# A change to a kernel

A Trainium2 kernel in Tile. Each change is traced through the code before it is run; then its result is given, and at the end why.

## The inputs

The reference program's inputs, by name, type and shape:

~~~text
x: float32 [4096, 512]
adj: float32 [4096, 4096]
L0_gnn_W: float32 [512, 512]
L0_gnn_b: float32 [512]
L0_gnn_src_proj: float32 [1, 8, 64]
L0_gnn_trg_proj: float32 [1, 8, 64]
L1_gnn_Wks: float32 [8, 512, 64]
L1_gnn_Wqs: float32 [8, 512, 64]
L1_gnn_Wvs: float32 [8, 512, 64]
L1_gnn_Wo: float32 [8, 64, 512]
~~~

## The kernel

This version passes the check below. Parts that the changes do not touch are left out, as marked.

~~~python
from collections import deque
from contextlib import ExitStack
import concourse.bass as bass
import concourse.tile as tile
from concourse import mybir
from concourse._compat import with_exitstack
from concourse.masks import make_identity
F32 = mybir.dt.float32
F32R = mybir.dt.float32r
BF16 = mybir.dt.bfloat16
I32 = mybir.dt.int32
AF = mybir.ActivationFunctionType
ALU = mybir.AluOpType
AX = mybir.AxisListType
PSUM = bass.MemoryType.PSUM
DRAM = bass.MemoryType.DRAM
P = 128
EPS = 1e-5
SLOPE = 0.01
BIG = 1e16
# ... lines 21 to 24 left out
class Background:
    def __init__(self):
        self.queue = deque()
    def add(self, gen):
        self.queue.append(gen)
    def step(self):
        while self.queue:
            try:
                next(self.queue[0])
                return
            except StopIteration:
                self.queue.popleft()
    def drain(self):
        while self.queue:
            self.step()
class Later:
# ... lines 41 to 43 left out
    def add(self, lag, fn, *args):
        self.due.append((self.now + lag, fn, args))
    def step(self):
        self.now += 1
        while self.due and self.due[0][0] <= self.now:
            _, fn, args = self.due.popleft()
            fn(*args)
    def flush(self):
        while self.due:
            _, fn, args = self.due.popleft()
            fn(*args)
# ... lines 55 to 69 left out
):
    nc = tc.nc
    N, DM = x.shape
    H, D = src_proj.shape[1:]
    HD = H * D
    NB = N // P
    KC = DM // P
    HC = HD // P
    W = 512
    RB = W // P
    NW = N // W
    GC = 8
    NG = NB // GC
    RPT = P // H
    assert DM == 512 and HD == 512 and D == 64 and N % 2048 == 0
    const = ctx.enter_context(tc.tile_pool(name="const", bufs=1))
    dram = ctx.enter_context(tc.tile_pool(name="dram", bufs=1, space=DRAM))
    ident = const.tile([P, P], F32, name="ident")
# ... lines 88 to 96 left out
    for i in range(2):
        nc.gpsimd.memset(headb[i * D : (i + 1) * D, i * 16 : (i + 1) * 16], 1.0)
# ... lines 99 to 101 left out
    nc.gpsimd.memset(nbound, -BOUND1)
    d1_d = dram.tile([P, NB, HD], F32, name="d1_d")
    v0_d = dram.tile([HC, P, NB, 2 * D], F32, name="v0_d")
    s_d = dram.tile([NB, P, H], F32, name="s_d")
    t_d = dram.tile([NB * H, P], F32, name="t_d")
    r_d = dram.tile([NB * H, P], F32, name="r_d")
    den_d = dram.tile([2, 4, W], F32, name="den_d")
# ... lines 109 to 117 stand in the diff
    kn = stat.tile([P, NW], F32, name="kn")
    qn = stat.tile([P, NW], F32, name="qn")
    flags = stat.tile([P, 2], I32, name="flags")
    def normed(pool, xt, n):
        mv = pool.tile([P, n, 2], F32, name="mv")
        for j in range(n):
            stats = pool.tile([P, 6], F32, name="stats")
            nc.vector.bn_stats(stats, xt[:, j, :])
            nc.vector.bn_aggr(mv[:, j, :], stats)
        rstd = pool.tile([P, n], F32, name="rstd")
        nc.scalar.activation(rstd, mv[:, :, 1], AF.Sqrt, bias=eps)
        nc.vector.reciprocal(rstd, rstd)
        def block(j):
            t = pool.tile([P, DM], F32, name="hn", bufs=2)
            nc.vector.tensor_scalar(t, xt[:, j, :], mv[:, j, 0:1], rstd[:, j : j + 1], ALU.subtract, ALU.mult)
            return t
        return block
    def rows_of(ap, nb):
        return ap[bass.ts(nb, W), :].rearrange("(r p) d -> p r d", p=P)
    def load_amax(nb, pool):
        for r in range(RB):
            part = pool.tile([P, N // 1024], F32, name="mxp")
            for q in range(N // 1024):
                a = pool.tile([P, 1024], F32, name="mxa")
                nc.sync.dma_start(a, adj[bass.ts(nb * RB + r, P), bass.ts(q, 1024)])
# ... lines 143 to 184 stand in the diff
                    nc.tensor.transpose(tp[:, bass.ts(kc, P)], hn[:, bass.ts(kc, P)], ident)
                hT = pw.tile([P, DM], F32, name="hT")
                nc.scalar.activation(hT, tp, AF.Relu)
                mp = psm.tile([P, HD], F32, name="mp")
                for kc in range(KC):
                    nc.tensor.matmul(
                        mp, lhsT=hT[:, bass.ts(kc, P)], rhs=wt[:, kc, :],
# ... lines 192 to 209 stand in the diff
                d1.rearrange("p r (h d) -> p (r h) d", d=D),
                wexp[:, blk, :].rearrange("p r h -> p (r h)").unsqueeze(2).to_broadcast([P, RB * H, D]),
            )
            for c in range(HC):
                nc.sync.dma_start(v0_d[c][:, blk, :], vs[:, :, bass.ts(c, 2 * D)])
        bg.drain()
        ext = pc.tile([P, P], F32, name="ext")
        nc.gpsimd.memset(ext, 0.0)
        by_head = trg.rearrange("p rb h -> p h rb")
        nc.vector.tensor_reduce(ext[:, 0:H], by_head, AX.X, ALU.max)
        nc.vector.tensor_reduce(ext[:, H : 2 * H], by_head, AX.X, ALU.min)
        nc.vector.tensor_scalar_mul(ext[:, H : 2 * H], ext[:, H : 2 * H], -1.0)
        tp = pst.tile([P, 512], F32, tag="tp", name="etp")
        nc.tensor.transpose(tp[:, :P], ext, ident)
        ecol = pc.tile([P, 1], F32, name="ecol")
        nc.vector.tensor_reduce(ecol, tp[:, :P], AX.X, ALU.max)
        ediag = pc.tile([P, P], F32, name="ediag")
        nc.vector.tensor_scalar_mul(ediag, ident, ecol)
        tp = pst.tile([P, 512], F32, tag="tp", name="ebp")
# ... lines 229 to 243 left out
        nc.scalar.activation(wratio, td, AF.Exp, scale=SLOPE)
        tmax = tb[:, :H].unsqueeze(1).to_broadcast([P, NB, H])
        tn = pc.tile([P, NB, H], F32, name="tn")
        nc.vector.tensor_sub(tn, trg, tmax)
        nc.scalar.activation(gexp, tn, AF.Exp, scale=1.0 - SLOPE)
        un = pc.tile([P, NB, H], F32, name="un")
        nc.vector.tensor_add(un, src, tmax)
        nc.vector.tensor_scalar_max(un, un, 0.0)
        rexp = pc.tile([P, NB, H], F32, name="rexp")
        nc.scalar.activation(rexp, un, AF.Exp, scale=SLOPE - 1.0)
        for rows, dst in ((rexp, r_d), (trg, t_d)):
            flat = rows.rearrange("p rb h -> p (rb h)")
            for k in range(NB // RPT):
                tp = pst.tile([P, 512], F32, tag="tp", name="ttp")
                nc.tensor.transpose(tp[:, :P], flat[:, bass.ts(k, P)], ident)
                tt = pw.tile([P, P], F32, name="tt")
                nc.vector.tensor_copy(tt, tp[:, :P])
                nc.sync.dma_start(dst[bass.ts(k, P), :], tt)
        nc.sync.dma_start(s_d.rearrange("rb p h -> p rb h"), src)
    def projections(nb, x1t, pw, pwt, ph, ptp, pmm):
        nc.sync.dma_start(rows_of(x1_d, nb), x1t)
        blk = slice(nb * RB, (nb + 1) * RB)
        f = pw.tile([P, RB], F32, name="f")
        nc.vector.tensor_scalar(f, amax[:, blk], 1.0, None, ALU.is_le)
        fd = pw.tile([P, RB, P], BF16, name="fd")
        for r in range(RB):
            nc.vector.tensor_scalar_mul(fd[:, r, :], identb, f[:, r : r + 1])
        mp = pmm.tile([P, W], F32, tag="mm", name="mpf")
        nc.tensor.matmul(mp, lhsT=onesb, rhs=fd.rearrange("p r n -> p (r n)"), start=True, stop=True)
        fb = pw.tile([P, W], F32, name="fb")
        nc.scalar.copy(fb, mp)
        hns = normed(pw, x1t, RB)
        yield
        hT = ph.tile([P, KC, W], F32, name="hT1")
        for j in range(RB):
            tp = ptp.tile([P, 512], F32, tag="tp", name="h1tp")
            hn = hns(j)
            for kc in range(KC):
# ... lines 282 to 297 stand in the diff
                mp = pmm.tile([P, W], F32, tag="mm", name="mpk")
                for kc in range(KC):
                    nc.tensor.matmul(
                        mp, lhsT=wt[:, kc, bass.ts(c, P)], rhs=hT[:, kc, :],
# ... lines 302 to 332 stand in the diff
                r = 32 * c
                nc.tensor.matmul(
                    np_[r : r + 32, :], lhsT=headb, rhs=sq[:, c, :], start=True, stop=True, tile_position=(0, r)
                )
# ... lines 337 to 343 stand in the diff
            mp = pmm.tile([P, W], F32, tag="mm", name="mpv")
            for kc in range(KC):
                nc.tensor.matmul(
                    mp, lhsT=hT[:, kc, bass.ts(j, P)], rhs=wt[:, kc, :],
                    start=(kc == 0), stop=(kc == KC - 1),
                )
            vst = pw.tile([P, HD], F32, name="vst", bufs=2)
            nc.scalar.copy(vst, mp)
            nc.sync.dma_start(v1_d[:, g, :, c0 + j, :].rearrange("c p d -> p c d"), vst.rearrange("p (c d) -> p c d", c=HC))
            yield
    def reciprocals(pool, dsb, slot):
# ... lines 355 to 362 left out
        rb = pool.tile([P, W], F32, name="rb")
        for i in range(2):
            nc.sync.dma_start(rb[i * D : (i + 1) * D, :], rec[i].partition_broadcast(D))
        return rb
    def layer0():
        with ExitStack() as s:
            pat = s.enter_context(tc.tile_pool(name="f0a", bufs=NB + 2))
            psl = s.enter_context(tc.tile_pool(name="f0s", bufs=2))
            pmx = s.enter_context(tc.tile_pool(name="f0m", bufs=2))
            pv = s.enter_context(tc.tile_pool(name="f0v", bufs=3))
            pr = s.enter_context(tc.tile_pool(name="f0r", bufs=2))
            pp = s.enter_context(tc.tile_pool(name="f0p", bufs=9))
            pu = s.enter_context(tc.tile_pool(name="f0u", bufs=6))
            pe = s.enter_context(tc.tile_pool(name="f0e", bufs=1))
            px = s.enter_context(tc.tile_pool(name="f0x", bufs=2))
            pw = s.enter_context(tc.tile_pool(name="f0w", bufs=1))
            pwt = s.enter_context(tc.tile_pool(name="f0wt", bufs=1))
            ph = s.enter_context(tc.tile_pool(name="f0h", bufs=1))
            ptp = s.enter_context(tc.tile_pool(name="f0tp", bufs=2, space=PSUM))
            pmm = s.enter_context(tc.tile_pool(name="f0mm", bufs=1, space=PSUM))
            prb = s.enter_context(tc.tile_pool(name="f0rb", bufs=3, space=PSUM))
            po = s.enter_context(tc.tile_pool(name="f0o", bufs=1, space=PSUM))
# ... lines 385 to 391 stand in the diff
                for m in range(N // 512):
                    sl = psl.tile([P, RB, 512], F32, name="sl")
# ... lines 394 to 399 stand in the diff
                            nc.tensor.transpose(tp[:, bass.ts(r, P)], sl[:, r, bass.ts(j, P)], ident)
                        a = pat.tile([P, W], F32, name="a")
                        nc.scalar.copy(a, tp)
                        at[nb].append(a)
                        yield
            def finish(nb, c, osb, dsb, x1t):
                rec = reciprocals(pe, dsb, c % 2)
                yield
                yield
                nc.vector.tensor_mul(osb, osb, rec)
                yield
                tp = ptp.tile([P, 512], F32, tag="tp", name="otp")
                for r in range(RB):
                    nc.tensor.transpose(tp[:, bass.ts(r, P)], osb[:, bass.ts(r, P)], ident)
                cols = x1t[:, :, bass.ts(c, 2 * D)]
                nc.vector.tensor_add(cols, cols, tp.rearrange("p (r i) -> p r i", r=RB))
                yield
            def row_factors(nb, c):
                rbt = []
                for i in range(2):
                    t = pr.tile([P, W], F32, name="rbt")
                    nc.sync.dma_start(
                        t.rearrange("p (rb n) -> p rb n", n=P),
# ... lines 423 to 432 stand in the diff
                u = pu.tile([P, W], F32, name="u")
                nc.gpsimd.tensor_add(u, q, p1)
                dst.append(u)
            def sums(d, c, us, last):
                for (mm, i), u in us:
                    r = 64 * (mm // 2 % 2) + 32 * i
                    nc.tensor.matmul(
                        d[r : r + 32, :], lhsT=wexp[:, mm, 2 * c + i : 2 * c + i + 1].to_broadcast([P, 32]),
                        rhs=u[0], start=(mm < 4), stop=last, tile_position=(0, r),
                    )
            def close(nb, c, o, d, x1t):
                osb = pe.tile([P, W], F32, name="osb")
                nc.scalar.copy(osb, o)
                dsb = pe.tile([P, W], F32, name="dsb")
# ... lines 447 to 461 stand in the diff
                    for m in range(NB):
# ... lines 463 to 474 stand in the diff
                            nc.tensor.matmul(
                                o[i * D : (i + 1) * D, :], lhsT=vt[:, m % GC, i * D : (i + 1) * D], rhs=ps[i],
                                start=(m == 0), stop=(m == NB - 1),
                            )
                        if m % 2 == 0:
                            ps0 = ps
                        else:
# ... lines 482 to 506 stand in the diff
            pt = s.enter_context(tc.tile_pool(name="g0t", bufs=2))
            pp = s.enter_context(tc.tile_pool(name="g0p", bufs=2))
            psb = s.enter_context(tc.tile_pool(name="g0s", bufs=2))
            ptr = s.enter_context(tc.tile_pool(name="g0tr", bufs=2, space=PSUM))
            po = s.enter_context(tc.tile_pool(name="g0o", bufs=2, space=PSUM))
            v = pk.tile([P, NB, HD], F32, name="v")
            nc.sync.dma_start(v, d1_d)
            with tc.For_i(0, NB, 1) as rb:
                a = pa.tile([P, N], F32, name="a")
                nc.sync.dma_start(a, adj[bass.ds(rb * P, P), :])
                sc = psb.tile([P, 1, H], F32, name="sc")
                nc.sync.dma_start(sc, s_d[bass.ds(rb, 1), :, :].rearrange("r p h -> p r h"))
                xt = psb.tile([P, DM], F32, name="xt")
                nc.sync.dma_start(xt, x[bass.ds(rb * P, P), :])
                am = psb.tile([P, 1], F32, name="am")
                nc.vector.tensor_reduce(am, a, AX.X, ALU.max)
                nc.sync.dma_start(am_d[bass.ds(rb, 1), :].rearrange("r p -> p r"), am)
                for h in range(H):
# ... lines 525 to 545 left out
                    for q in range(N // 512):
# ... lines 547 to 550 left out
                        nc.scalar.copy(pT, tr)
                        for j in range(4):
                            mb = q * 4 + j
                            nc.tensor.matmul(
                                o, lhsT=pT[:, bass.ts(j, P)], rhs=v[:, mb, bass.ts(h, D)],
                                start=(mb == 0), stop=(mb == NB - 1),
                            )
                    den = psb.tile([P, 1], F32, name="gden")
                    nc.vector.tensor_reduce(den, sm2, AX.X, ALU.add)
                    nc.vector.reciprocal(den, den)
                    cols = xt[:, bass.ts(h, D)]
                    nc.vector.scalar_tensor_tensor(cols, o, den, cols, ALU.mult, ALU.add)
                nc.sync.dma_start(x1_d[bass.ds(rb * P, P), :], xt)
            nc.sync.dma_start(amax, am_d.rearrange("r p -> p r"))
        with ExitStack() as s:
            px = s.enter_context(tc.tile_pool(name="g0x", bufs=2))
            pw = s.enter_context(tc.tile_pool(name="g0w", bufs=1))
            pwt = s.enter_context(tc.tile_pool(name="g0wt", bufs=2))
            ph = s.enter_context(tc.tile_pool(name="g0h", bufs=1))
            ptp = s.enter_context(tc.tile_pool(name="g0tp", bufs=2, space=PSUM))
            pmm = s.enter_context(tc.tile_pool(name="g0mm", bufs=2, space=PSUM))
            for nb in range(NW):
                x1t = px.tile([P, RB, DM], F32, name="gx1t")
                nc.sync.dma_start(x1t, rows_of(x1_d, nb))
                for _ in projections(nb, x1t, pw, pwt, ph, ptp, pmm):
                    pass
    go0 = nc.values_load(flags[0:1, 0:1], min_val=0, max_val=1)
    with tc.If(go0 > 0) as cmp0:
        layer0()
    with cmp0.Else():
        layer0_general()
    l0.close()
    with ExitStack() as s:
        pg = s.enter_context(tc.tile_pool(name="gd", bufs=1))
        pgp = s.enter_context(tc.tile_pool(name="gdp", bufs=1, space=PSUM))
        km = pg.tile([P, 1], F32, name="km")
        qm = pg.tile([P, 1], F32, name="qm")
        nc.vector.tensor_reduce(km, kn, AX.X, ALU.max)
        nc.vector.tensor_reduce(qm, qn, AX.X, ALU.max)
        nc.vector.tensor_mul(km, km, qm)
        ok = pg.tile([P, 1], F32, name="ok")
        nc.vector.tensor_scalar(ok, km, BOUND1 * BOUND1 * D, None, ALU.is_le)
        cnt = pgp.tile([P, 512], F32, name="cnt")
        nc.tensor.matmul(cnt[:, 0:1], lhsT=ones, rhs=ok, start=True, stop=True)
        nc.vector.tensor_scalar(ok, cnt[:, 0:1], P - 0.5, None, ALU.is_ge)
# ... lines 596 to 609 stand in the diff
            pd = s.enter_context(tc.tile_pool(name="f1dn", bufs=1, space=PSUM))
            ptp = s.enter_context(tc.tile_pool(name="f1tp", bufs=2, space=PSUM))
            wot = pc.tile([P, HC, DM], F32, name="wot")
            nc.sync.dma_start(wot, wo.rearrange("h d o -> (h d) o").rearrange("(c p) o -> p c o", p=P))
            top = pc.tile([P, NB], F32, name="top")
            nc.vector.tensor_scalar(top, amax, 1.0, -1.0, ALU.max, ALU.add)
            nc.vector.tensor_scalar_mul(top, top, BIG)
            bg = Background()
# ... lines 618 to 645 stand in the diff
                yield
                nc.vector.tensor_mul(att[:, c, :], osb, rec)
                yield
            def output(nb, att):
                for j in range(RB):
                    xt = pe.tile([P, DM], F32, name="xo")
                    nc.sync.dma_start(xt, x1_d[bass.ts(nb * RB + j, P), :])
                    tp = ptp.tile([P, 512], F32, tag="tp", name="wtp1")
                    for c in range(HC):
                        nc.tensor.matmul(
                            tp, lhsT=att[:, c, bass.ts(j, P)], rhs=wot[:, c, :], start=(c == 0), stop=(c == HC - 1)
                        )
                    nc.vector.tensor_add(xt, xt, tp)
                    nc.sync.dma_start(out[bass.ts(nb * RB + j, P), :], xt)
                    yield
            dm = [[] for _ in range(NW + 1)]
            NP = NB // 2
            state = {}
# ... lines 664 to 674 stand in the diff
                kt, vt = state["kv"]
                qt = state["q"]
                es = []
                for i in range(2):
                    sc = psc.tile([P, 2, W], F32, name="sc1")
# ... lines 680 to 686 stand in the diff
                    nc.vector.tensor_add(e, sc, dm[nb][cp // 2][:, 2 * (cp % 2) : 2 * (cp % 2) + 2, :])
                    nc.scalar.activation(e, e, AF.Exp, bias=nbound)
                    u = pu.tile([P, W], F32, name="u")
                    nc.gpsimd.tensor_add(u, e[:, 0, :], e[:, 1, :])
                    es.append((e, u))
                return nb, c, cp, vt, es
# ... lines 693 to 695 left out
            def sums(d, four, cp):
                for r, u in four:
                    nc.tensor.matmul(
                        d[r : r + 32, :], lhsT=ones[:, :32], rhs=u,
                        start=(cp < 4), stop=(cp == NP - 1), tile_position=(0, r),
                    )
            def close(nb, c, o, d):
                if c == 0:
                    state["att"] = pa.tile([P, HC, W], F32, name="att")
                osb = pe.tile([P, W], F32, name="osb1")
                nc.scalar.copy(osb, o)
                dsb = pe.tile([P, W], F32, name="dsb1")
                nc.scalar.copy(dsb, d)
                bg.add(finish(nb, c, osb, dsb, state["att"]))
                if c == HC - 1:
                    bg.add(output(nb, state["att"]))
            def values(nb, c, cp, vt, es):
# ... lines 713 to 727 left out
                if len(us) == 2:
                    late.add(1, join, us)
                    for i in range(2):
                        state["four"].append((64 * (cp // 2 % 2) + 32 * i, us[0][i]))
                    state["us"] = []
                if cp % 4 == 3:
                    late.add(2, sums, d, state["four"], cp)
                    state["four"] = []
                if cp == NP - 1:
                    late.add(2, close, nb, c, o, d)
            for _ in penalties(0):
                pass
            pending = None
            for nb in range(NW):
                nxt = penalties(nb + 1) if nb + 1 < NW else None
                for c in range(HC):
                    for cp in range(NP):
                        sc = scores(nb, c, cp)
                        if pending is not None:
                            values(*pending)
# ... lines 748 to 754 stand in the diff
                        pass
            values(*pending)
            late.flush()
            bg.drain()
    def layer1_general():
        CH = 1024
        NCH = N // CH
        with ExitStack() as s:
            kv = s.enter_context(tc.tile_pool(name="g1kv", bufs=1))
            kT = kv.tile([P, HC, N], F32, name="kT")
            vv = kv.tile([P, NB, HD], F32, name="vv")
            with ExitStack() as s2:
                pc = s2.enter_context(tc.tile_pool(name="g1c", bufs=1))
                pw = s2.enter_context(tc.tile_pool(name="g1w", bufs=1))
                pb = s2.enter_context(tc.tile_pool(name="g1b", bufs=1))
                pst = s2.enter_context(tc.tile_pool(name="g1t", bufs=2, space=PSUM))
                psm = s2.enter_context(tc.tile_pool(name="g1m", bufs=4, space=PSUM))
                ws = []
                for nm_, w in (("wk", wks), ("wq", wqs), ("wv", wvs)):
                    wt = pc.tile([P, KC, HD], F32, name=nm_)
# ... lines 775 to 778 left out
                for nb in range(NW):
                    hT = pb.tile([P, KC, W], F32, name="ghT")
                    xt = pb.tile([P, RB, DM], F32, name="gxt")
                    nc.sync.dma_start(xt, rows_of(x1_d, nb))
                    hns = normed(pw, xt, RB)
                    for j in range(RB):
                        tp = pst.tile([P, KC, P], F32, name="gtp")
# ... lines 786 to 789 left out
                    for c in range(HC):
                        for w, kind in ((wk, 0), (wq, 1)):
                            mp = psm.tile([P, W], F32, tag="mp", name="gmp")
                            for kc in range(KC):
                                nc.tensor.matmul(
                                    mp, lhsT=w[:, kc, bass.ts(c, P)], rhs=hT[:, kc, :],
# ... lines 796 to 803 left out
                    for j in range(RB):
                        mp = psm.tile([P, W], F32, tag="mp", name="gmpv")
                        for kc in range(KC):
                            nc.tensor.matmul(
                                mp, lhsT=hT[:, kc, bass.ts(j, P)], rhs=wv[:, kc, :],
# ... lines 809 to 811 left out
            pk = s.enter_context(tc.tile_pool(name="g1k", bufs=1))
            psb = s.enter_context(tc.tile_pool(name="g1s", bufs=1))
            pp = s.enter_context(tc.tile_pool(name="g1p", bufs=2))
            psc = s.enter_context(tc.tile_pool(name="g1sc", bufs=2, space=PSUM))
# ... lines 816 to 899 left out
def kernel(**inputs):
# ... lines 901 to 907 left out
    for name in _INS:
        a = _np.ascontiguousarray(inputs[name])
        arrays[f"in_{name}_dram"] = a
        args.append(nc.dram_tensor(f"in_{name}_dram", a.shape, _mybir.dt.from_np(a.dtype), kind="ExternalInput").ap())
    shape = tuple(inputs["x"].shape)
    args.append(nc.dram_tensor("out_0_dram", shape, F32, kind="ExternalOutput").ap())
# ... lines 914 to 917 left out
~~~

## The check

Each version is built for the chip and then run in the instruction-level simulator with its race detector on. The run must end, and the outputs must be finite and agree with the reference within bounds. A version can fail by a data race, a semaphore race, a deadlock, NaN or inf, wrong values, a read of memory that it has not written, or a refusal by the build. The simulator fills memory that was never written with NaN and refuses most reads of bytes that still belong to an earlier tile. Tile gives a tile its slot at its first write; tiles of one tag take their slots in the order in which the code first writes them, while other ready work may be reordered; a deadlock over slots is found when the kernel is built.

## Change 1, to the kernel above

~~~diff
--- before.py
+++ after.py
@@ -109,9 +109,10 @@
     rec_d = dram.tile([2, 2, W], F32, name="rec_d")
     am_d = dram.tile([NB, P], F32, name="am_d")
     x1_d = dram.tile([N, DM], F32, name="x1_d")
-    k_d = dram.tile([HC, NG, P, GC // 2, 2, 2 * P], F32, name="k_d")
+    k_d = dram.tile([HC, NG, P, 2, GC // 2, 2 * P], F32, name="k_d")
     v1_d = dram.tile([HC, NG, P, GC, 2 * D], F32, name="v1_d")
-    q_d = dram.tile([NW, HC, P, 2, 2, W], F32, name="q_d")
+    q_d = dram.tile([NW, HC, P, 2, W], F32, name="q_d")
+    w1_d = dram.tile([3, P, KC, HD], F32, name="w1_d")
     qg_d = dram.tile([P, HC, N], F32, name="qg_d")
     stat = ctx.enter_context(tc.tile_pool(name="stat", bufs=1))
     amax = stat.tile([P, NB], F32, name="amax")
@@ -143,42 +144,28 @@
                 nc.vector.tensor_reduce(part[:, q : q + 1], a, AX.X, ALU.max)
                 yield
             nc.vector.tensor_reduce(amax[:, nb * RB + r : nb * RB + r + 1], part, AX.X, ALU.max)
-    l0 = ExitStack()
-    keep = l0.enter_context(tc.tile_pool(name="l0keep", bufs=1))
-    wexp = keep.tile([P, NB, H], F32, name="wexp")
-    gexp = keep.tile([P, NB, H], F32, name="gexp")
-    wratio = keep.tile([P, NB // 2, H], F32, name="wratio")
-    with ExitStack() as s0:
-        pc = s0.enter_context(tc.tile_pool(name="p0c", bufs=1))
-        pw = s0.enter_context(tc.tile_pool(name="p0", bufs=3))
-        pb = s0.enter_context(tc.tile_pool(name="p0b", bufs=2))
-        pst = s0.enter_context(tc.tile_pool(name="p0t", bufs=3, space=PSUM))
-        psm = s0.enter_context(tc.tile_pool(name="p0m", bufs=3, space=PSUM))
+    def features(pc, pw, pb, pst, psm):
         wn = pc.tile([P, HC, DM], F32, name="wn")
         nc.sync.dma_start(wn, w0.rearrange("(c p) i -> p c i", p=P))
         bb = pc.tile([P, HD], F32, name="bb")
-        proj = pc.tile([P, 2, HD], F32, name="proj")
-        src = pc.tile([P, NB, H], F32, name="src")
-        trg = pc.tile([P, NB, H], F32, name="trg")
+        xts = {}
+        def load(nb):
+            xts[nb] = pb.tile([P, RB, DM], F32, name="xt")
+            nc.sync.dma_start(xts[nb], rows_of(x, nb))
+        load(0)
+        nc.sync.dma_start(bb, b0.partition_broadcast(P))
         wt = pc.tile([P, KC, HD], F32, name="wt")
         for kc in range(KC):
             tp = pst.tile([P, 512], F32, tag="tp", name="wtp")
             for c in range(HC):
                 nc.tensor.transpose(tp[:, bass.ts(c, P)], wn[:, c, bass.ts(kc, P)], ident)
             nc.scalar.copy(wt[:, kc, :], tp)
-        bg = Background()
-        bg.add(load_amax(0, pb))
         for nb in range(NW):
-            xt = pb.tile([P, RB, DM], F32, name="xt")
-            nc.sync.dma_start(xt, rows_of(x, nb))
-            if nb == 0:
-                nc.sync.dma_start(bb, b0.partition_broadcast(P))
-                nc.sync.dma_start(proj[:, 0, :], src_proj.rearrange("x h d -> (x h d)").partition_broadcast(P))
-                nc.sync.dma_start(proj[:, 1, :], trg_proj.rearrange("x h d -> (x h d)").partition_broadcast(P))
-            hns = normed(pw, xt, RB)
+            if nb + 1 < NW:
+                load(nb + 1)
+            hns = normed(pw, xts[nb], RB)
             d1 = pb.tile([P, RB, HD], F32, name="d1")
             for j in range(RB):
-                rb = nb * RB + j
                 tp = pst.tile([P, 512], F32, tag="tp", name="htp")
                 hn = hns(j)
                 for kc in range(KC):
@@ -192,18 +179,44 @@
                         start=(kc == 0), stop=(kc == KC - 1),
                     )
                 nc.vector.tensor_add(d1[:, j, :], mp, bb)
+            yield nb, d1
+    l0 = ExitStack()
+    keep = l0.enter_context(tc.tile_pool(name="l0keep", bufs=1))
+    wexp = keep.tile([P, NB, H], F32, name="wexp")
+    gexp = keep.tile([P, NB, H], F32, name="gexp")
+    wratio = keep.tile([P, NB // 2, H], F32, name="wratio")
+    with ExitStack() as s0:
+        pc = s0.enter_context(tc.tile_pool(name="p0c", bufs=1))
+        pw = s0.enter_context(tc.tile_pool(name="p0", bufs=3))
+        pb = s0.enter_context(tc.tile_pool(name="p0b", bufs=2))
+        pst = s0.enter_context(tc.tile_pool(name="p0t", bufs=3, space=PSUM))
+        psm = s0.enter_context(tc.tile_pool(name="p0m", bufs=3, space=PSUM))
+        for k, w in enumerate((wks, wqs, wvs)):
+            for kc in range(KC):
+                nc.scalar.dma_start(
+                    w1_d[k, :, kc, :].rearrange("p (h d) -> p h d", d=D),
+                    w[:, bass.ts(kc, P), :].rearrange("h p d -> p h d"),
+                )
+        src = pc.tile([P, NB, H], F32, name="src")
+        trg = pc.tile([P, NB, H], F32, name="trg")
+        proj = pc.tile([P, 2, HD], F32, name="proj")
+        bg = Background()
+        bg.add(load_amax(0, pb))
+        for nb, d1 in features(pc, pw, pb, pst, psm):
+            if nb == 0:
+                nc.sync.dma_start(proj[:, 0, :], src_proj.rearrange("x h d -> (x h d)").partition_broadcast(P))
+                nc.sync.dma_start(proj[:, 1, :], trg_proj.rearrange("x h d -> (x h d)").partition_broadcast(P))
+            blk = slice(nb * RB, (nb + 1) * RB)
+            for j in range(RB):
                 pr = pw.tile([P, 2, HD], F32, name="pr")
                 for s in range(2):
                     nc.gpsimd.tensor_mul(pr[:, s, :], d1[:, j, :], proj[:, s, :])
                 for s, dst in ((0, src), (1, trg)):
                     nc.vector.tensor_reduce(
-                        dst[:, rb, :], pr[:, s, :].rearrange("p (h d) -> p h d", d=D), AX.X, ALU.add
+                        dst[:, nb * RB + j, :], pr[:, s, :].rearrange("p (h d) -> p h d", d=D), AX.X, ALU.add
                     )
                 bg.step()
-                bg.step()
-            blk = slice(nb * RB, (nb + 1) * RB)
             nc.scalar.activation(wexp[:, blk, :], trg[:, blk, :], AF.Exp, scale=SLOPE)
-            nc.sync.dma_start(d1_d[:, blk, :], d1)
             vs = pb.tile([P, RB, HD], F32, name="vs")
             nc.vector.tensor_mul(
                 vs.rearrange("p r (h d) -> p (r h) d", d=D),
@@ -282,16 +295,12 @@
                 nc.tensor.transpose(tp[:, bass.ts(kc, P)], hn[:, bass.ts(kc, P)], ident)
             nc.scalar.activation(hT[:, :, bass.ts(j, P)], tp.rearrange("p (k n) -> p k n", k=KC), AF.Relu)
             yield
-        def weights(w):
+        def weights(k):
             wt = pwt.tile([P, KC, HD], F32, name="w1")
-            for kc in range(KC):
-                nc.sync.dma_start(
-                    wt[:, kc, :].rearrange("p (h d) -> p h d", d=D),
-                    w[:, bass.ts(kc, P), :].rearrange("h p d -> p h d"),
-                )
+            nc.sync.dma_start(wt, w1_d[k])
             return wt
-        for kind, w in enumerate((wks, wqs)):
-            wt = weights(w)
+        for kind in range(2):
+            wt = weights(kind)
             sq = pw.tile([P, HC, W], BF16, name="sq")
             yield
             for c in range(HC):
@@ -302,31 +311,21 @@
                         start=(kc == 0), stop=(kc == KC - 1),
                     )
                 nc.scalar.activation(sq[:, c, :], mp, AF.Square)
-                hi = pw.tile([P, W], F32R, name="hi")
-                lo = pw.tile([P, W], F32R, name="lo")
+                hl = pw.tile([P, 2, W], F32R, name="hl")
                 if kind == 0:
-                    nc.scalar.copy(hi, mp)
-                    nc.vector.tensor_sub(lo, mp, hi.bitcast(F32))
+                    nc.scalar.copy(hl[:, 0, :], mp)
+                    nc.vector.tensor_sub(hl[:, 1, :], mp, hl[:, 0, :].bitcast(F32))
+                    g, cp = (nb * RB) // GC, ((nb * RB) % GC) // 2
+                    nc.sync.dma_start(
+                        k_d[c, g, :, :, cp : cp + RB // 2, :],
+                        hl.bitcast(F32).rearrange("p t (k n) -> p t k n", n=2 * P),
+                    )
                 else:
                     qf = pw.tile([P, W], F32, name="qf")
                     nc.vector.scalar_tensor_tensor(qf, mp, 1.0 / D**0.5, fb, ALU.mult, ALU.mult)
-                    nc.scalar.copy(hi, qf)
-                    nc.vector.tensor_sub(lo, qf, hi.bitcast(F32))
-                for i in range(2):
-                    rows = slice(i * D, (i + 1) * D)
-                    for part, t in enumerate((hi, lo)):
-                        if kind == 0:
-                            g, cp = (nb * RB) // GC, ((nb * RB) % GC) // 2
-                            nc.sync.dma_start(
-                                k_d[c, g, part * D : (part + 1) * D, cp : cp + RB // 2, i, :],
-                                t[rows, :].bitcast(F32).rearrange("p (k n) -> p k n", n=2 * P),
-                            )
-                        else:
-                            for half in range(2):
-                                nc.sync.dma_start(
-                                    q_d[nb, c, half * D : (half + 1) * D, i, part, :],
-                                    t[rows, :].bitcast(F32),
-                                )
+                    nc.scalar.copy(hl[:, 0, :], qf)
+                    nc.vector.tensor_sub(hl[:, 1, :], qf, hl[:, 0, :].bitcast(F32))
+                    nc.sync.dma_start(q_d[nb, c], hl.bitcast(F32))
                 yield
             np_ = pmm.tile([P, W], F32, tag="mm", name="mpn")
             for c in range(HC):
@@ -337,7 +336,7 @@
             nrm = kn if kind == 0 else qn
             nc.vector.tensor_reduce(nrm[:, nb : nb + 1], np_, AX.X, ALU.max)
             yield
-        wt = weights(wvs)
+        wt = weights(2)
         yield
         g, c0 = (nb * RB) // GC, (nb * RB) % GC
         for j in range(RB):
@@ -385,7 +384,7 @@
             pd = s.enter_context(tc.tile_pool(name="f0d", bufs=1, space=PSUM))
             bg = Background()
             late = Later()
-            def masks(nb):
+            def masks(nb, pieces=True):
                 blk = slice(nb * RB, (nb + 1) * RB)
                 nmax = pe.tile([P, RB], F32, name="nmax")
                 nc.vector.tensor_scalar_mul(nmax, amax[:, blk], -1.0)
@@ -394,6 +393,8 @@
                     nc.sync.dma_start(sl, adj[bass.ts(nb, W), bass.ts(m, 512)].rearrange("(r p) m -> p r m", p=P))
                     for r in range(RB):
                         nc.scalar.activation(sl[:, r, :], sl[:, r, :], AF.Exp, bias=nmax[:, r : r + 1])
+                        if pieces:
+                            yield
                     for j in range(4):
                         tp = ptp.tile([P, 512], F32, tag="tp", name="atp")
                         for r in range(RB):
@@ -423,10 +424,12 @@
                         r_d.rearrange("(rb h) n -> h rb n", h=H)[2 * c + i, nb * RB : (nb + 1) * RB, :]
                         .partition_broadcast(P),
                     )
-                    tp = prb.tile([P, W], F32, name="rbp")
-                    nc.scalar.copy(tp, t)
-                    rbt.append(tp)
+                    rbt.append(t)
                 return rbt
+            def to_psum(t):
+                tp = prb.tile([P, W], F32, name="rbp")
+                nc.scalar.copy(tp, t)
+                return tp
             def presum(dst, h, m, p0, p1):
                 q = pu.tile([P, W], F32, name="q", bufs=2)
                 nc.scalar.mul(q, p0, wratio[:, m // 2, h : h + 1])
@@ -447,15 +450,19 @@
                 nc.scalar.copy(dsb, d)
                 bg.add(finish(nb, c, osb, dsb, x1t))
             at = [[] for _ in range(NW + 1)]
-            bg.add(load_amax(1, pmx))
-            for _ in masks(0):
+            mx = Background()
+            mx.add(load_amax(1, pmx))
+            rbt = row_factors(0, 0)
+            rbp = [to_psum(rbt[0])]
+            for _ in masks(0, False):
                 pass
             for nb in range(NW):
                 x1t = px.tile([P, RB, DM], F32, name="x1t")
                 nc.sync.dma_start(x1t, rows_of(x, nb))
                 nxt = masks(nb + 1) if nb + 1 < NW else None
                 for c in range(HC):
-                    rbt = row_factors(nb, c)
+                    rbp.append(to_psum(rbt[1]))
+                    rb0, rb1 = rbp
                     o = po.tile([P, W], F32, name="o")
                     d = pd.tile([P, W], F32, name="d")
                     us = []
@@ -463,12 +470,16 @@
                         if m % GC == 0:
                             vt = pv.tile([P, GC, 2 * D], F32, name="vt")
                             nc.sync.dma_start(vt, v0_d[c][:, m : m + GC, :])
+                        if m == NB // 4 and (c + 1 < HC or nb + 1 < NW):
+                            rbt = row_factors(nb + (c + 1) // HC, (c + 1) % HC)
+                        if m == NB - 4 and (c + 1 < HC or nb + 1 < NW):
+                            rbp = [to_psum(rbt[0])]
                         ps = []
                         for i in range(2):
                             h = 2 * c + i
                             p_ = pp.tile([P, W], F32, name="p")
                             nc.vector.scalar_tensor_tensor(
-                                p_, rbt[i], gexp[:, m, h : h + 1], at[nb][m], ALU.max, ALU.mult
+                                p_, (rb0, rb1)[i], gexp[:, m, h : h + 1], at[nb][m], ALU.max, ALU.mult
                             )
                             ps.append(p_)
                         for i in range(2):
@@ -482,25 +493,39 @@
                             for i in range(2):
                                 us.append(((m, i), []))
                                 presum(us[-1][1], 2 * c + i, m, ps0[i], ps[i])
-                            bg.step()
                         if m % 4 == 3:
                             late.add(4, sums, d, c, us, m == NB - 1)
                             us = []
                         if m == NB - 1:
                             late.add(4, close, nb, c, o, d, x1t)
+                        if c < HC - 1 and m % 3 == 2 or c == HC - 1 and m % 8 == 7:
+                            bg.step()
+                        if m % 8 == 4:
+                            mx.step()
                         if c == HC - 1 and nxt is not None and m > 0:
-                            next(nxt)
+                            next(nxt, None)
+                            next(nxt, None)
                         late.step()
                 if nxt is not None:
                     for _ in nxt:
                         pass
-                late.flush()
+                bg.drain()
+                mx.drain()
                 if nb + 2 < NW:
-                    bg.add(load_amax(nb + 2, pmx))
-                bg.add(projections(nb, x1t, pw, pwt, ph, ptp, pmm))
+                    mx.add(load_amax(nb + 2, pmx))
+                late.add(0, lambda nb=nb, x1t=x1t: bg.add(projections(nb, x1t, pw, pwt, ph, ptp, pmm)))
+            late.flush()
             bg.drain()
     def layer0_general():
         HALF = N // 2
+        with ExitStack() as s:
+            pc = s.enter_context(tc.tile_pool(name="g0pc", bufs=1))
+            pw = s.enter_context(tc.tile_pool(name="g0pw", bufs=2))
+            pb = s.enter_context(tc.tile_pool(name="g0pb", bufs=2))
+            pst = s.enter_context(tc.tile_pool(name="g0pt", bufs=2, space=PSUM))
+            psm = s.enter_context(tc.tile_pool(name="g0pm", bufs=2, space=PSUM))
+            for nb, d1 in features(pc, pw, pb, pst, psm):
+                nc.sync.dma_start(d1_d[:, nb * RB : (nb + 1) * RB, :], d1)
         with ExitStack() as s:
             pk = s.enter_context(tc.tile_pool(name="g0k", bufs=1))
             pa = s.enter_context(tc.tile_pool(name="g0a", bufs=1))
@@ -596,14 +621,15 @@
         nc.vector.tensor_copy(flags[:, 1:2], ok)
     def layer1():
         with ExitStack() as s:
-            pdm = s.enter_context(tc.tile_pool(name="f1d", bufs=N // 512 + 4))
-            psl = s.enter_context(tc.tile_pool(name="f1s", bufs=2))
+            pdm = s.enter_context(tc.tile_pool(name="f1d", bufs=2 * N // 512))
+            psl = s.enter_context(tc.tile_pool(name="f1s", bufs=4))
+            psb = s.enter_context(tc.tile_pool(name="f1b", bufs=2))
             pk = s.enter_context(tc.tile_pool(name="f1k", bufs=2))
             pq = s.enter_context(tc.tile_pool(name="f1q", bufs=2))
             pp = s.enter_context(tc.tile_pool(name="f1p", bufs=6))
             pe = s.enter_context(tc.tile_pool(name="f1e", bufs=2))
             pa = s.enter_context(tc.tile_pool(name="f1at", bufs=2))
-            pu = s.enter_context(tc.tile_pool(name="f1u", bufs=12))
+            pu = s.enter_context(tc.tile_pool(name="f1u", bufs=10))
             pc = s.enter_context(tc.tile_pool(name="f1c", bufs=1))
             psc = s.enter_context(tc.tile_pool(name="f1sc", bufs=2, space=PSUM))
             po = s.enter_context(tc.tile_pool(name="f1o", bufs=1, space=PSUM))
@@ -618,28 +644,25 @@
             late = Later()
             def penalties(nb):
                 for m in range(N // 512):
-                    sl = psl.tile([P, RB, 512], F32, name="sl1")
-                    nc.sync.dma_start(sl, adj[bass.ts(nb, W), bass.ts(m, 512)].rearrange("(r p) m -> p r m", p=P))
-                    if m == nb:
-                        for r in range(RB):
-                            diag = sl[:, r, bass.ts(r, P)]
-                            nc.vector.tensor_max(diag, diag, ident)
-                    nc.vector.tensor_scalar(sl, sl, 0.0, -1.0, ALU.max, ALU.add)
-                    sb = psl.tile([P, RB, 512], BF16, name="sb")
-                    yield
+                    sb = psb.tile([P, RB, 512], BF16, name="sb")
                     for r in range(RB):
                         rb = nb * RB + r
-                        nc.vector.tensor_scalar(
-                            sb[:, r, :], sl[:, r, :], BIG, top[:, rb : rb + 1], ALU.mult, ALU.subtract
-                        )
+                        sl = psl.tile([P, 512], F32, name="sl1")
+                        nc.sync.dma_start(sl, adj[bass.ts(rb, P), bass.ts(m, 512)])
+                        if m == nb:
+                            diag = sl[:, bass.ts(r, P)]
+                            nc.vector.tensor_max(diag, diag, ident)
+                        nc.vector.tensor_scalar(sl, sl, 0.0, -1.0, ALU.max, ALU.add)
+                        nc.vector.tensor_scalar(sb[:, r, :], sl, BIG, top[:, rb : rb + 1], ALU.mult, ALU.subtract)
+                        yield
                     t = pdm.tile([P, 4, W], BF16, name="dm")
+                    dm[nb].append(t)
                     for j in range(4):
                         tp = ptp.tile([P, 512], BF16, tag="tp", name="ptp")
                         for r in range(RB):
                             nc.tensor.transpose(tp[:, bass.ts(r, P)], sb[:, r, bass.ts(j, P)], identb)
                         nc.scalar.copy(t[:, j, :], tp)
-                    dm[nb].append(t)
-                    yield
+                        yield
             def finish(nb, c, osb, dsb, att):
                 rec = reciprocals(pe, dsb, c % 2)
                 yield
@@ -664,11 +687,18 @@
             def scores(nb, c, cp):
                 if cp == 0:
                     qt = state["q"] = pq.tile([P, 2, 2, W], F32R, name="qt")
-                    nc.sync.dma_start(qt.bitcast(F32), q_d[nb, c])
+                    for half in range(2):
+                        nc.sync.dma_start(
+                            qt[half * D : (half + 1) * D].bitcast(F32), q_d[nb, c].rearrange("(i d) t n -> d i t n", i=2)
+                        )
                 g, l = cp // (GC // 2), cp % (GC // 2)
                 if l == 0:
-                    kt = pk.tile([P, GC // 2, 2, 2 * P], F32R, name="kt")
-                    nc.sync.dma_start(kt.bitcast(F32), k_d[c, g])
+                    kt = pk.tile([P, 2, GC // 2, 2 * P], F32R, name="kt")
+                    for part in range(2):
+                        nc.sync.dma_start(
+                            kt[part * D : (part + 1) * D].bitcast(F32),
+                            k_d[c, g, :, part, :, :].rearrange("(i d) k n -> d i k n", i=2),
+                        )
                     vt = pk.tile([P, GC, 2 * D], F32, name="vt1")
                     nc.sync.dma_start(vt, v1_d[c, g])
                     state["kv"] = kt, vt
@@ -680,7 +710,7 @@
                     for k in range(2):
                         for part in range(2):
                             nc.tensor.matmul(
-                                sc[:, k, :], lhsT=kt[:, l, i, bass.ts(k, P)], rhs=qt[:, i, 1 - part, :],
+                                sc[:, k, :], lhsT=kt[:, i, l, bass.ts(k, P)], rhs=qt[:, i, 1 - part, :],
                                 start=(part == 0), stop=(part == 1),
                             )
                     e = pp.tile([P, 2, W], F32, name="e")
@@ -748,7 +778,7 @@
                         pending = sc
                         bg.step()
                         late.step()
-                        if nxt is not None and (c == 2 and cp % 2 == 0 or c == 3 and cp % 2 == 1 and cp > 2):
+                        if nxt is not None:
                             next(nxt, None)
                 if nxt is not None:
                     for _ in nxt:
~~~

### Trace

1. Hunks, in order.
- `k_d` becomes `[HC, NG, P, 2, GC//2, 2P]`, `q_d` becomes `[NW, HC, P, 2, W]`, and DRAM tile `w1_d` is new.
- The first phase moves into generator `features`: `xt` is loaded one block ahead, `d1_d` is no longer written there, and `bg.step()` runs once per `j`.
- `w1_d` is filled by scalar-queue DMAs.
- `projections`: `weights(k)` reads `w1_d`, and one `hl` tile replaces `hi` and `lo`.
- `masks` gets `pieces`, with four more yields per chunk.
- `row_factors` keeps SBUF tiles, and `to_psum` fills tag `rbp` (3 bufs).
- Layer 0 main loop: `amax` loads move to a second queue `mx`. `bg.step` runs at `m % 3 == 2` for c<3 and at `m % 8 == 7` for c=3. There are two `next(nxt, None)` per m. The flush at each block's end goes, and projections are queued through `late.add(0, ...)`.
- `layer0_general` runs `features` and writes `d1_d`.
- Layer 1: new pool sizes, finer `penalties`, split `qt`/`kt` loads, and lhsT index `kt[:, i, l, ...]`.

2. K layout. The writer puts partition `i*64+d`, part `t`, pairs `cp:cp+2` into `k_d[c, g, :, :, cp : cp + RB // 2, :]`. The reader takes `k_d[c, g, :, part]` as `(i d) k n -> d i k n` into partitions `part*64+d` of `kt [P,2,4,256]`. `kt[:, i, l, bass.ts(k, P)]` thus holds head i with hi rows over lo rows, as before. The partition step stays in dim 0 on the SBUF side and the regrouping is on the DRAM side, which suits the DMA partition rule. Each descriptor run is long.

3. Q layout. `q_d[nb, c]` is `(i d) t n`. Each half of `qt` receives `d i t n`, and `qt[:, i, 1 - part, :]` selects the same bytes as the old duplicate stores. Values agree.

4. `w1_d`: `w1_d[k, :, kc, :]` is written for k=0..2 and kc=0..3 before any `weights(k)`. The source `h p d -> p h d` matches the old load. Every byte of `wt` is covered.

5. `features`. `load(nb + 1)` is block nb+1's first write of `xt`. With two slots it takes block nb-1's slot, whose readers were traced in the previous pass. `proj` is loaded after the first yield and before its first multiply. `d1` has two slots and its readers follow the yield. In the general path `d1_d` is filled for all blocks before `nc.sync.dma_start(v, d1_d)`. Nothing breaks.

6. `rbp`: in one c, `rb0` and `rb1` are live and `to_psum(rbt[0])` at m=NB-4 takes the third slot. The next `to_psum(rbt[1])` takes old `rb0`'s slot after its last reader at m=NB-1. `rbt` has two slots, and both old tiles were copied before the reload at m=NB//4. Sound.

7. Which N? The assert allows multiples of 2048. In `layer1_general`, `kT` and `vv` together take 32·N bytes per partition: 128 KiB at 4096 and 256 KiB at 8192, above the 224 KiB partition the Trainium skill's SBUF page gives. At 6144 they take 192 KiB, with the other pools still to place. N=4096 (NB=32, NW=8) or 2048 is therefore the likely size. The trace uses 4096.

8. Is `amax` of block nb+1 ready for `masks(nb+1)`? `load_amax` yields RB·N/1024 = 16 times, and row r's final reduce comes on the step after its four yields. `mx.step()` runs at m=4,12,20,28, so 12 times in c=0..2. The first `next(nxt, None)` is at c=3, m=1, and executes `nc.vector.tensor_scalar_mul(nmax, amax[:, blk], -1.0)`. After 12 steps only rows 0 and 1 are reduced. At nb=0 columns 6 and 7 have no printed writer before this read. In program order this reads never-written bytes. It is a real fault, met only if the program builds.

9. `bg` queue at nb=1. At the end of nb=0 `late` holds `close` for c=3 and the lambda. Both fire at m=2 of c=0, after that m's `bg.step`. Steps left are 9 in c=0 (m=5..29), 10 in c=1 and 10 in c=2, making 29 before c=3. `finish` has 4 yields. `projections` has 1+4, then 2·(1+4+1), then 1+4, so 22. The order is finish(3), projections, finish(0) queued at c=1 m=2, finish(1) queued at c=2 m=2.

10. So 26 steps pass before finish(0) begins. Steps 27 to 29 cover it through its `tensor_mul`. Its fourth part, holding `tp = ptp.tile(... name="otp")` and the transposes reading `osb`, is step 30, at c=3 m=7. `close` of c=1, which allocates the next `osb` in `pe` (one slot), was traced at c=2 m=2. That `nc.scalar.copy(osb, o)` must wait for finish(0)'s transposes. Does anything prevent those from going early?

11. `otp` shares tag `tp`, two slots, first-written in code order. By c=3 m=7 masks(2) has had 12 nexts (m=1..6). Nexts 5 to 8 traced four `atp` tiles, each copied to an `a` tile. `pat` has NB+2=34 slots and block 1 holds 32, so two are free. The third `a` needs `at[1][0]` released, and its last reader is c=3's `scalar_tensor_tensor` at m=0.

12. Can c=3, m=0 run? Its `p` tiles follow all of c=2's in a 9-slot tag. Those are freed by matmuls into c=2's `o`. `po` has one slot, and c=2's `o` needs c=1's `o` copied out, which is the stalled copy of step 10. Only about nine `p` tiles of c=2 can be written.

13. The ring closes: copy to `osb` (c=1) → finish(0)'s `otp` → `atp` 2 and 3 holding both `tp` slots → third `a` → c=3 `p` → c=2 matmuls → c=2 `o` → that copy. Reordering of ready work does not help, since each link is a slot or a data dependency. In c=0 nothing stalls: `osb` of the old c=3 was free once the drain had run.

14. At N=2048 there are 4+5+5=14 steps before c=3, so finish(0) lies further behind the masks and the drain comes after all of them. The same ring forms. The removed step at every odd m gave 16 per c, 48 before c=3, enough for finish(0).

15. Layer 1, briefly. `pdm` holds 2·N/512=16 `dm` tiles, two full blocks. `dm[nb].append(t)` precedes the fills, but `penalties(nb+1)` is exhausted before its block starts. `next` runs once per cp: 64 calls for 8·(4+4)=64 yields. `u` falls from 12 to 10; `four` holds four `u` tiles plus the ones in flight, and no closed cycle appears there.

16. Weighing. The slot ring in layer 0 is met at build, before any simulated instruction. The early read of `amax` would be met second, in simulation. The build is expected to report a deadlock over slots.

Verdict before the run: it deadlocks (chance of passing: 4 in 100).

### Result

The version deadlocked.

~~~text
DeadlockException: Deadlock detected!
Tile x1t_7543 (needed by I-7544, InstDMACopy from kernel.py::461) is waiting for a slot of tag 'x1t' (without tag= or offset=, a tile's tag is its name) of pool 'f0x' (bufs=2); all of that tag's slots are held by x1t_3349, x1t_5446.
Tile rbt_4912 (needed by I-4913, InstDMACopy from kernel.py::422) is waiting for a slot of tag 'rbt' (without tag= or offset=, a tile's tag is its name) of pool 'f0r' (bufs=2); all of that tag's slots are held by rbt_4417, rbt_4910.
Tile rbp_4743 (needed by I-4744, InstTensorCopy from kernel.py::431) is waiting for a slot of tag 'rbp' (without tag= or offset=, a tile's tag is its name) of pool 'f0rb' (bufs=3); all of that tag's slots are held by rbp_4231, rbp_4292, rbp_4693.
Tile o_4294 (needed by I-4302, InstMatmult from kernel.py::486) is waiting for a slot of tag 'o' (without tag= or offset=, a tile's tag is its name) of pool 'f0o' (bufs=1); all of that tag's slots are held by o_3818.
Tile osb_4340 (needed by I-4341, InstTensorCopy from kernel.py::448) is waiting for a slot of tag 'osb' (without tag= or offset=, a tile's tag is its name) of pool 'f0e' (bufs=1); all of that tag's slots are held by osb_3855.
Tile vt_4647 (needed by I-4648, InstDMACopy from kernel.py::472) is waiting for a slot of tag 'vt' (without tag= or offset=, a tile's tag is its name) of pool 'f0v' (bufs=3); all of that tag's slots are held by vt_4296, vt_4413, vt_4528.
Tile p_4360 (needed by I-4361, InstTensorScalarPtr from kernel.py::481) is waiting for a slot of tag 'p' (without tag= or offset=, a tile's tag is its name) of pool 'f0p' (bufs=9); all of that tag's slots are held by p_4298, p_4300, p_4304, p_4306, p_4318, p_4320, p_4344, p_4346, p_4358.
[cut]
~~~

## Trying a fix

Steps 9 to 13 found this ring: osb_4340, the c=1 copy, waits for osb_3855, whose finish(0) is queued behind projections and behind the mask tiles; o_4294 and p_4360 stall after it. Finishes must run first. Step 8's early read of `amax` is mended too.

~~~diff
--- before.py
+++ after.py
@@ -449,5 +449,5 @@
                 dsb = pe.tile([P, W], F32, name="dsb")
                 nc.scalar.copy(dsb, d)
-                bg.add(finish(nb, c, osb, dsb, x1t))
+                bg.queue.appendleft(finish(nb, c, osb, dsb, x1t))
             at = [[] for _ in range(NW + 1)]
             mx = Background()
@@ -501,5 +501,5 @@
                         if c < HC - 1 and m % 3 == 2 or c == HC - 1 and m % 8 == 7:
                             bg.step()
-                        if m % 8 == 4:
+                        if m % 4 == 0:
                             mx.step()
                         if c == HC - 1 and nxt is not None and m > 0:
~~~

finish(0) and finish(1) now end at m=14 of the next c, before another `osb` is written; finish(2) ends at m=31, and the c=3 matmuls do not need it. The queue is drained before each c=3 close, so finish(3) still precedes projections. `mx` makes 24 steps before c=3 against 17 needed. The remaining risk is a fault in layer 1 or in the left-out lines that the build stop hid. Chance of passing: 82 in 100.

The patched version passed the check.

The pass bears out the slot ring of steps 9 to 13, for the check; the patched version was not run on a chip. The patch cures the fault; both hunks ran together, so neither is proven alone. "Finishes must run first" is too strong: by count, `bg.step()` at every odd m would also do. Given up is the queue's plain order: five `projections` pieces fall to the block-end drain.

## Why change 1 failed

The rule is in the text of the check above: a slot is given at the first write, in code order within a tag. A deferred part must therefore get its shared-tag tile before all the slots of that tag are filled by tiles that wait on work it holds up. In the earlier passing kernel the steps at every odd m, 48 before c=3, covered 4+16+22+4 = 46, so finish(0) was through before the masks began.

On a chip. The build stops while the instructions are being ordered, so no program exists and nothing reaches a chip.

The trace in hindsight. The forecast of a deadlock was right, and steps 9 to 13 decided it.

Step 13 has one false aside: "`osb` of the old c=3 was free once the drain had run". That `close` fires at c=0, m=2, after the drain, and its `otp` is traced at c=0, m=14. The ring does not depend on it.

Step 14's 16 and 48 hold for N=4096. At 2048 they are 8 and 24.

Step 7 guessed N, and the ids settle 4096: one c has four `vt`. The `tp` and `a` links are likely only, since the message is cut.

Step 8's early `amax` read stands by the printed lines (12 steps, 17 needed), but no run showed it. The patched version removes it with `mx.step()` at every fourth m.

To carry over. When background work is stepped less often or queued behind a longer generator, count the steps before each deferred part. Then check whether a shared-tag tile it needs is first written after enough tiles to fill that tag, all of which wait for a later loop pass, while that pass waits for a slot the deferred part still holds.
